# A change to a kernel

A Trainium2 kernel in raw Bass. Each change is traced through the code before it is run; then its result is given, and at the end why.

## The inputs

The reference program's inputs, by name, type and shape:

~~~text
x: float32 [16, 128, 256]
cond_2048: float32 [16, 256]
L0_cond_Wq: float32 [128, 128]
L0_cond_Wo: float32 [128, 128]
L1_cond_ada_w: float32 [256, 1536]
L1_cond_ada_b: float32 [1536]
L1_cond_qkv_w: float32 [256, 6144]
L1_cond_qkv_b: float32 [6144]
L1_cond_out_w: float32 [2048, 256]
L1_cond_out_b: float32 [256]
L1_cond_ffn_w1: float32 [256, 1024]
L1_cond_ffn_b1: float32 [1024]
L1_cond_ffn_w2: float32 [1024, 256]
L1_cond_ffn_b2: float32 [256]
~~~

## The kernel

This version passes the check below. Parts that the changes do not touch are left out, as marked.

~~~python
from contextlib import ExitStack
import concourse.bass as bass
from concourse import mybir
ALU = mybir.AluOpType
ACT = mybir.ActivationFunctionType
F32 = mybir.dt.float32
F32R = mybir.dt.float32r
I32 = mybir.dt.int32
AX_X = mybir.AxisListType.X
P = 128
B, T, DIM = 16, 128, 256
NH, DK = 8, 16
UNITS = B // 2 * 4
NEG = -1e30
H, DH = 16, 128
KT = DIM // P
# ... lines 17 to 20 left out
NG = B // GB
GT = GB * T
HP = 32
ROWS_ONE = 48
BIASES = 12 + KT + MC + KT + 3 * H
EPS = 1e-6
QKV_COLS = KT * 3 * INNER
CHUNK = 1024
# ... lines 29 to 33 left out
def wait(eng, sem, value):
    if not isinstance(value, int) or value > 0:
        eng.wait_ge(sem, value)
def build(nc, x, cond, Wq, Wo, ada_w, ada_b, qkv_w, qkv_b, out_w, out_b, ffn_w1, ffn_b1, ffn_w2, ffn_b2, consts, out):
    top = ExitStack()
    def sem(name):
        return top.enter_context(nc.semaphore(name))
    def sb(ctx, name, shape, dt=F32):
        return ctx.enter_context(nc.sbuf_tensor(name, shape, dt))
    with top:
        X = sb(top, "X", [P, B, DIM])
        w_hi = sb(top, "w_hi", [P, QKV_COLS], F32R)
        w_lo = sb(top, "w_lo", [P, QKV_COLS], F32R)
        cst = sb(top, "cst", [P, C_ID + P])
        ada = sb(top, "ada", [P, 12, B])
        gb1 = sb(top, "gb1", [P, KT, B])
        gb2 = sb(top, "gb2", [P, KT, B])
# ... lines 51 to 56 left out
        psum.append(top.enter_context(nc.psum_tensor("pair", [P, 2, 512], F32)))
        ring = top.enter_context(nc.psum_tensor("ring", [P, 4, 512], F32))
        banks = psum[0:2] + [psum[2][:, i, :] for i in range(2)] + [ring[:, i, :] for i in range(4)]
        norm1 = Norm(sem, sb, top, "one")
        dve_n1, pe_n1 = sem("dve_n1"), sem("pe_n1")
        first_block(nc, sem, sb, x, cond, Wq, Wo, ada_w, ada_b, qkv_w, qkv_b, out_b, ffn_b1, ffn_b2,
                    consts, X, w_hi, w_lo, cst, ada, gb1, gb2, bias, qkvb, qb_s, adab, ob, b2, ident, psum, ring,
                    norm1, dve_n1, pe_n1)
        kept = nc.dram_tensor("kept", (B, T, DIM), F32).ap()
        saved, act_x2, dve_x2, pe_f1 = (sem(n) for n in ("saved", "act_x2", "dve_x2", "pe_f1"))
        norm2 = Norm(sem, sb, top, "two")
        x2f = sb(top, "x2f", [P, KT, B * T])
        wo_hi = sb(top, "wo_hi", [P, H * DIM], F32R)
        wo_lo = sb(top, "wo_lo", [P, H * DIM], F32R)
        attention(nc, sem, sb, kept, saved, norm1, dve_n1, pe_n1, norm2, X, w_hi, w_lo, wo_hi, wo_lo, ada, gb1, qkvb,
                  qb_s, ident, banks, out_w, ffn_w1, ffn_w2, x2f, act_x2, dve_x2, pe_f1)
        ffn(nc, sem, sb, kept, norm2, x2f, act_x2, dve_x2, pe_f1, X, w_hi, w_lo, wo_hi, wo_lo, ada, gb2, b1, ident,
            banks, out)
class Norm:
    def __init__(self, sem, sb, ctx, tag):
# ... lines 77 to 84 left out
        self.act_sums, self.act_squares = sem(f"act_sums_{tag}"), sem(f"act_squares_{tag}")
        self.linked = sem(f"linked_{tag}")
def transposed(nc, ident, xn, half, bank):
    for k in range(KT):
# ... lines 89 to 92 left out
def row_sums(nc, norm, X, g, junk):
    for b in range(GB):
        last = nc.scalar.activation(junk(b), X[:, bass.ds(g * GB + b, 1), :].rearrange("p o d -> p (o d)"), ACT.Identity,
                                    accum_out=norm.sums[:, b:b + 1])
    last.then_inc(norm.act_sums, 1)
def row_means(dve, norm, g):
    wait(dve, norm.act_sums, g + 1)
    dve.tensor_scalar(norm.mean[:, :], norm.sums[:, :], -1.0 / DIM, None, ALU.mult).then_inc(norm.linked, 1)
def row_squares(nc, act, norm, X, g, junk):
    wait(act, norm.linked, g * LINKS + 1)
    nc.scalar.copy(norm.taken[:, :], norm.mean[:, 0:1])
    for b in range(GB):
        last = nc.scalar.activation(junk(b), X[:, bass.ds(g * GB + b, 1), :].rearrange("p o d -> p (o d)"), ACT.Square,
                                    bias=norm.mean[:, b:b + 1], accum_out=norm.squares[:, b:b + 1])
    last.then_inc(norm.act_squares, 1)
def deviations(dve, norm, g):
    wait(dve, norm.act_squares, g + 1)
    dve.tensor_scalar(norm.var[:, :], norm.squares[:, :], 1.0 / DIM, EPS, ALU.mult, ALU.add).then_inc(norm.linked, 1)
    wait(dve, norm.linked, g * LINKS + 2)
    dve.tensor_scalar(norm.half[:, :], norm.var[:, :], -0.5, None, ALU.mult)
    dve.tensor_scalar(norm.rst[:, :].bitcast(I32), norm.var[:, :].bitcast(I32), -0.5, 1597463007.0,
                      ALU.mult, ALU.add).then_inc(norm.linked, 1)
    wait(dve, norm.linked, g * LINKS + 3)
    for i in range(3):
        dve.tensor_tensor(norm.work[:, :], norm.rst[:, :], norm.rst[:, :], ALU.mult).then_inc(norm.linked, 1)
        wait(dve, norm.linked, g * LINKS + 4 + 3 * i)
        dve.tensor_tensor(norm.work[:, :], norm.work[:, :], norm.half[:, :], ALU.mult).then_inc(norm.linked, 1)
        wait(dve, norm.linked, g * LINKS + 5 + 3 * i)
        dve.scalar_tensor_tensor(norm.rst[:, :], norm.work[:, :], 1.5, norm.rst[:, :], ALU.add,
                                 ALU.mult).then_inc(norm.linked, 1)
        wait(dve, norm.linked, g * LINKS + 6 + 3 * i)
def normal_rows(dve, norm, xn, X, g):
    for b in range(GB):
        last = dve.tensor_scalar(xn(b), X[:, bass.ds(g * GB + b, 1), :].rearrange("p o d -> p (o d)"),
                                 norm.mean[:, b:b + 1], norm.rst[:, b:b + 1], ALU.add, ALU.mult)
    return last
def first_block(nc, sem, sb, x, cond, Wq, Wo, ada_w, ada_b, qkv_w, qkv_b, out_b, ffn_b1, ffn_b2,
                consts, X, w_hi, w_lo, cst, ada, gb1, gb2, bias, qkvb, qb_s, adab, ob, b2, ident, psum, ring,
                norm1, dve_n1, pe_n1):
# ... lines 132 to 137 stand in the diff
        wT = sb(ctx, "wT", [P, 2, P])
        wq_h = sb(ctx, "wq_h", [P, P], F32R)
        wq_l = sb(ctx, "wq_l", [P, P], F32R)
        identr = sb(ctx, "identr", [P, P], F32R)
        cndT = sb(ctx, "cndT", [P, KT, B])
        mb = sb(ctx, "mb", [P, 2, 512])
        rows = sb(ctx, "rows", [B, 2, DIM])
        xm = sb(ctx, "xm", [P, 512])
        xh = sb(ctx, "xh", [P, 512], F32R)
        xl = sb(ctx, "xl", [P, 512], F32R)
        qh = sb(ctx, "qh", [P, 512], F32R)
        ql = sb(ctx, "ql", [P, 512], F32R)
        QS = sb(ctx, "QS", [P, 2, 4, 512], F32R)
        KS = sb(ctx, "KS", [P, 2, 4, 512], F32R)
        mx = sb(ctx, "mx", [P, 4, 2], F32R)
        pt = sb(ctx, "pt", [P, 2, 2, 2, 512])
        V = sb(ctx, "V", [P, 2, 4, NH, HP])
        late = sb(ctx, "late", [P, 2048])
        rin = sb(ctx, "rin", [P, 2, 2 * NH])
        stage = sb(ctx, "stage", [P, 2, CHUNK])
        oT = late[:, 0:1024].rearrange("p (b n) -> p b n", b=2)
        ctxs = late[:, 1024:1536].rearrange("p (i n) -> p i n", i=4)
        ctxT = late[:, 1536:2048]
        first = pt[:, 0, :, :, :].rearrange("p a s n -> p (a s n)")
        wqo = first[:, 0:2 * P].rearrange("p (i n) -> p i n", i=2)
# ... lines 163 to 174 stand in the diff
        act_set, dve_set, set_done, pool_set, pe_wT, pe_ada, ada_done = (sem(n) for n in (
            "act_set", "dve_set", "set_done", "pool_set", "pe_wT", "pe_ada", "ada_done"))
        pool_m, pool_x, pe_q, act_q1, dve_ql, pe_v, act_v = (sem(n) for n in (
            "pool_m", "pool_x", "pe_q1", "act_q1", "dve_ql", "pe_v", "act_v"))
        pe_s, dve_max, pe_sh, act_exp, pe_pv = (sem(n) for n in ("pe_s", "dve_max", "pe_sh", "act_exp", "pe_pv"))
        act_o, pe_oT, dve_rin, dve_ctx, pe_ctxT, act_ctxT, pe_out, dve_x, act_hi, pool_lo = (sem(n) for n in (
# ... lines 181 to 186 stand in the diff
            g, r = divmod(n - lag, 4)
            return g if r == 0 and 0 <= g < NGR else None
# ... lines 189 to 257 stand in the diff
                        if c < CHUNKS:
                            weights(c)
            @block.gpsimd
            def _(pool):
# ... lines 262 to 268 stand in the diff
                    wait(pool, pool_m, 2 * g + 1)
                    wait(pool, pe_q, g)
                    pool.tensor_copy(xh[:, :], xm[:, :]).then_inc(pool_m, 1)
# ... lines 272 to 291 stand in the diff
                def project(g):
                    wait(pe, pool_x, g + 1)
                    wait(pe, act_v, max(g - 1, min(g, 1)))
                    if g == 2:
                        pe.wait_ge(act_q1, 2)
                        pe.wait_ge(dve_ql, 2)
                    products(nc, vbank[:, :], lambda k: wq_h[:, :], lambda k: wq_l[:, :], lambda k: xh[:, :],
                             lambda k: xl[:, :], True, True, range(1)).then_inc(pe_q, 1)
                def values(g):
                    taken = min(g + 2, NGR) if g else 1
                    wait(pe, act_q1, taken)
                    wait(pe, dve_ql, taken)
                    for bk in range(4):
                        last = nc.tensor.matmul(vbank[:, bk * P:(bk + 1) * P],
                                                X[:, 2 * g + bk // 2, bk % 2 * P:(bk % 2 + 1) * P], wT[:, 0, :],
                                                start=True, stop=True)
                    last.then_inc(pe_v, 1)
                def modulations(part):
                    for m in range(3 * part, 3 * part + 3):
                        for k in range(KT):
                            last = nc.tensor.matmul(tbank[:, m * B:(m + 1) * B], aw[k][:, m * P:(m + 1) * P],
                                                    cndT[:, k, :], start=(k == 0), stop=(k == KT - 1))
                    last.then_inc(pe_ada, 1)
# ... lines 315 to 321 stand in the diff
                            r = slice(64 * s, 64 * s + ROWS_ONE + 1)
                            k0 = b * 256 + kt * P
                            last = nc.tensor.matmul(ring[:, 2 * b + s, kt * 256:kt * 256 + 256],
                                                    KS[r, g % 2, j, k0:k0 + P], QS[r, g % 2, j, b * 256:b * 256 + 256],
                                                    start=(kt == 0), stop=True, skip_group_check=True)
                            if kt == 1:
                                last.then_inc(pe_s, 1)
                def shift(n, b):
                    for s in range(2):
                        wait(pe, dve_max, 4 * n + 2 * b + s + 1)
                        for qt in range(2):
                            out = ring[:, 2 * b + s, :].rearrange("p (k q) -> p k q", k=2)[:, :, qt * P:(qt + 1) * P]
                            last = nc.tensor.matmul(out, mx[:, 2 * b + s, qt:qt + 1].to_broadcast([P, P]),
                                                    identr[:, None, :].to_broadcast([P, 2, P]),
                                                    start=False, stop=True, skip_group_check=True)
                        last.then_inc(pe_sh, 1)
                def pv(n, kt):
                    g, j = divmod(n, 4)
                    col = j % 2 * 256
                    for b in range(2):
                        for s in range(2):
                            row = (2 * s + b) * HP
                            last = nc.tensor.matmul(O[row:row + HP, j // 2, col:col + 256],
                                                    V[:, g % 2, b * 2 + kt, 2 * j + s, :],
                                                    pt[:, n % 2, b, s, kt * 256:kt * 256 + 256],
                                                    start=(kt == 0), stop=(kt == 1))
# ... lines 348 to 354 stand in the diff
                    last = nc.tensor.transpose(tbank[:, 256 + k * B:256 + (k + 1) * B], cnd[:, k * P:(k + 1) * P],
                                               ident[0:B, 0:B])
                last.then_inc(pe_wT, 1)
                pe.wait_ge(act_set, 1)
                pe.wait_ge(dve_set, 1)
                project(0)
                values(0)
                project(1)
# ... lines 363 to 375 stand in the diff
                        g = tail_of(n, 5 + t)
                        if g is not None:
                            wait(pe, act_o, 2 * g + t + 1)
                            if t == 0:
                                wait(pe, dve_x, g)
                                if g == 0:
                                    pe.wait_ge(ada_done, 1)
                            else:
                                wait(pe, dve_ctx, 2 * g + 1)
                            for qt in range(2):
                                for jj in range(2):
                                    last = nc.tensor.transpose(tbank[:, (2 * qt + jj) * P:(2 * qt + jj + 1) * P],
# ... lines 388 to 398 left out
                        nc.tensor.matmul(tbank[:, :], wT[:, 1, :], ctxT, start=True, stop=True).then_inc(pe_out, 1)
                    if n % 4 == 2 and n // 4 + 2 < NGR:
                        project(n // 4 + 2)
                    if n % 4 == 3 and n // 4 + 1 < NGR:
                        values(n // 4 + 1)
                    if 0 <= n - 1 < UNITS:
                        if (n - 1) % 4 == 0:
                            wait(pe, act_v, (n - 1) // 4 + 1)
                        if (n - 1) % 2 == 0:
                            wait(pe, act_o, (n - 1) // 2 - 1)
                        wait(pe, act_exp, 4 * n)
                        pv(n - 1, 0)
# ... lines 411 to 418 stand in the diff
                        pe.wait_ge(dve_n1, 1)
                        pe.wait_ge(act_exp, 4 * UNITS)
                        for half in range(2):
# ... lines 422 to 427 stand in the diff
                nc.scalar.copy(wq_h[:, :], tbank[:, 0:P]).then_inc(act_set, 1)
                def queries(g):
                    wait(act, pe_q, g + 1)
                    if g:
                        act.wait_ge(l_qd[(g - 1) % 2], LG * ((g - 1) // 2 + 1))
                    nc.scalar.copy(qh[:, :], vbank[:, :]).then_inc(act_q1, 1)
                def values(g):
                    wait(act, pe_v, g + 1)
                    if g == 0:
                        act.wait_ge(pool_set, 1)
                    nc.scalar.copy(V[:, g % 2, :, :, 0:DK],
                                   vbank[:, :].rearrange("p (k h d) -> p k h d", k=4, h=NH)).then_inc(act_v, 1)
                def exponentials(n, b):
# ... lines 441 to 444 left out
                    for s in range(2):
                        wait(act, pe_sh, 4 * n + 2 * b + s + 1)
                        nc.scalar.activation(pt[:, n % 2, b, s, :], ring[:, 2 * b + s, :], ACT.Exp,
                                             scale=DK ** -0.5).then_inc(act_exp, 1)
                def sums(g, half):
# ... lines 450 to 454 left out
                    nc.scalar.copy(oT[:, half, :], O[:, half, :]).then_inc(act_o, 1)
# ... lines 456 to 458 left out
                for n in range(LAST + 1):
                    if 0 <= n - 1 < UNITS:
                        exponentials(n - 1, 1)
                    if n % 4 == 2 and n // 4 + 2 < NGR:
                        queries(n // 4 + 2)
                    g = tail_of(n, 4)
                    if g is not None:
                        sums(g, 0)
                    g = tail_of(n, 5)
                    if g is not None:
                        sums(g, 1)
                    g = tail_of(n, 7)
                    if g is not None:
                        wait(act, pe_ctxT, g + 1)
# ... lines 473 to 482 stand in the diff
                        act.wait_ge(pool_x, NGR)
                        act.wait_ge(l_q[(NGR - 1) % 2], LQ * (NGR // 2))
                        act.wait_ge(dve_x, 2)
                        row_sums(nc, norm1, X, 0, normal)
                    if n == UNITS - 3:
                        row_squares(nc, act, norm1, X, 0, normal)
            @block.vector
            def _(dve):
                count = [0]
                def chain(ins):
                    count[0] += 1
# ... lines 494 to 500 left out
                        wait(dve, pe_s, 4 * n + 2 * b + s + 1)
                        dve.tensor_reduce(mx[:, 2 * b + s, :], ring[:, 2 * b + s, :].rearrange("p (k q) -> p k q", k=2),
                                          AX_X, ALU.max, negate=True).then_inc(dve_max, 1)
                def modulated():
                    dve.wait_ge(pe_ada, 4)
                    chain(dve.tensor_copy(bias[:, :], tbank[:, 12 * B:12 * B + BIASES]))
                    chain(dve.tensor_tensor(ada[:, :, :], tbank[:, 0:12 * B].rearrange("p (m b) -> p m b", m=12),
                                            adab[:, :, None].to_broadcast([P, 12, B]), ALU.add))
                    chain(dve.tensor_scalar(ada[:, 2:4, :], ada[:, 2:4, :], 1.0, None, ALU.add))
                    chain(dve.tensor_scalar(ada[:, 8:10, :], ada[:, 8:10, :], 1.0, None, ALU.add))
                    chain(dve.tensor_tensor(gb1[:, :, :], ada[:, 4:6, :], ob[:, :, None].to_broadcast([P, KT, B]),
                                            ALU.mult))
# ... lines 513 to 518 stand in the diff
                dve.tensor_copy(cndT[:, :, :], tbank[:, 256:256 + KT * B].rearrange("p (k n) -> p k n", k=KT))
                dve.tensor_copy(wT[:, :, :], tbank[:, 0:256].rearrange("p (i n) -> p i n", i=2)).then_inc(dve_set, 1)
                low(0)
                low(1)
                for n in range(LAST + 1):
                    if n < UNITS:
                        maxima(n, 0)
                    if n == 1:
                        modulated()
                    if n % 4 == 2 and n // 4 + 2 < NGR:
                        low(n // 4 + 2)
                    for t in range(2):
                        g = tail_of(n, 5 + t)
                        if g is not None:
                            wait(dve, pe_oT, 2 * g + t + 1)
                            ov = tbank[:, :].rearrange("p (h d) -> p h d", d=HP)
                            dve.reciprocal(rin[:, t, :], ov[:, :, DK]).then_inc(dve_rin, 1)
# ... lines 536 to 539 left out
                            for b in range(2):
                                last = dve.tensor_tensor(
                                    ctxs[:, 2 * b:2 * b + 2, 64 * t:64 * t + 64].rearrange("p q (y e) -> p q y e", y=4),
                                    ov_b[:, :, :, b, 0:DK], rin_b[:, :, :, b, None].to_broadcast([P, 2, 4, DK]),
                                    ALU.mult)
                            last.then_inc(dve_ctx, 1)
                    g = tail_of(n, 8)
                    if g is not None:
                        wait(dve, pe_out, g + 1)
                        xg = X[:, 2 * g:2 * g + 2, :]
                        dve.tensor_tensor(xg, tbank[:, :].rearrange("p (b d) -> p b d", b=2), xg,
                                          ALU.add).then_inc(dve_x, 1)
# ... lines 552 to 555 left out
                    if n == UNITS:
                        deviations(dve, norm1, 0)
                        normal_rows(dve, norm1, normal, X, 0).then_inc(dve_n1, 1)
def products(nc, bank, w_hi, w_lo, x_hi, x_lo, start, stop, ks):
    terms = [(w, x, k) for k in ks for w, x in ((w_hi, x_hi), (w_hi, x_lo), (w_lo, x_hi))]
# ... lines 561 to 563 left out
def split_input(w_hi, w_lo):
    return [w[:, X2_COL:X2_COL + KT * B * T].rearrange("p (k t) -> p k t", k=KT) for w in (w_hi, w_lo)]
def hidden(nc, bank, w_hi, w_lo, gn, cn):
    x2 = split_input(w_hi, w_lo)
    return products(nc, bank[:, :],
                    lambda k: w_hi[:, FFN_BLOCKS[k] + cn * P:FFN_BLOCKS[k] + (cn + 1) * P],
                    lambda k: w_lo[:, FFN_BLOCKS[k] + cn * P:FFN_BLOCKS[k] + (cn + 1) * P],
                    lambda k: x2[0][:, k, bass.ds(gn * GT, GT)],
                    lambda k: x2[1][:, k, bass.ds(gn * GT, GT)], True, True, range(KT))
def attention(nc, sem, sb, kept, saved, norm1, dve_n1, pe_n1, norm2, X, w_hi, w_lo, wo_hi, wo_lo, ada, gb1, qkvb,
# ... lines 574 to 577 left out
    with ExitStack() as ctx:
        x1f = sb(ctx, "x1f", [P, KT, GT])
        x1h = sb(ctx, "x1h", [P, KT, GT], F32R)
        x1l = sb(ctx, "x1l", [P, KT, GT], F32R)
# ... lines 582 to 588 left out
        yg = sb(ctx, "yg", [P, KT, GT])
# ... lines 590 to 595 left out
        (act_x1, dve_x1, pe_q, act_q, pe_k, act_k, pe_vv, dve_v, pe_sc, dve_mx, act_ex, dve_ri, pool_p, pe_pt, dve_pt,
         pe_o, act_oh, dve_ol, pe_y, act_y, dve_y, pe_yt, dve_xa, act_m1, dve_m1, dve_n2, pe_n2,
         act_m2, dve_m2, l_ffn, act_fhi, pool_flo, l_wo, act_wo, pool_wo) = (sem(n) for n in (
# ... lines 599 to 603 left out
        def run(eng, step):
# ... lines 605 to 607 left out
            with eng.Fori(1, NG - 1) as g:
# ... lines 609 to 621 left out
        with nc.Block() as block:
            @block.sync
            def _(sp):
                sp.dma_start(kept.rearrange("b p d -> p b d"), X[:, :, :]).then_inc(saved, 16)
                w2 = ffn_w2.rearrange("(c p) n -> p c n", p=P)
                outw_v = out_w.rearrange("(h p) n -> p h n", p=P)
                for i in range(8):
                    if i:
                        sp.wait_ge(pool_wo, i)
                    sp.dma_start(raw[:, :].rearrange("p (h n) -> p h n", h=2), outw_v[:, 2 * i:2 * i + 2, :]
                                 ).then_inc(l_wo, 16)
                sp.wait_ge(pool_wo, 8)
                for i in range(8):
                    if i:
                        sp.wait_ge(pool_flo, i)
                    k, half = divmod(i, 2)
                    if k < KT:
                        sp.dma_start(raw[:, :], ffn_w1[k * P:(k + 1) * P, half * 512:half * 512 + 512]
                                     ).then_inc(l_ffn, 16)
                    else:
                        c = (i - 2 * KT) * 2
                        sp.dma_start(raw[:, :].rearrange("p (c n) -> p c n", n=DIM), w2[:, c:c + 2, :]
                                     ).then_inc(l_ffn, 16)
            @block.tensor
            def _(pe):
                pe.wait_ge(act_m1, 1)
                pe.wait_ge(dve_m1, 1)
                def project(bank, part, hd):
                    def w(t):
                        return lambda k: t[:, k * 3 * INNER + part * INNER + hd * DH:
                                           k * 3 * INNER + part * INNER + (hd + 1) * DH]
                    return products(nc, bank[:, :], w(w_hi), w(w_lo), lambda k: x1h[:, k, :], lambda k: x1l[:, k, :],
                                    True, True, range(KT))
                def step(g, h):
# ... lines 656 to 669 left out
                    if isinstance(g, int) and g == NG and h == 0:
                        hidden(nc, Kb, w_hi, w_lo, 0, 1).then_inc(pe_f1, 1)
                    if n is not None:
# ... lines 673 to 675 left out
                        for b in range(GB):
                            t = slice(b * T, (b + 1) * T)
# ... lines 678 to 693 left out
                    if isinstance(g, int) and g == NG - 1 and h == H - 1:
# ... lines 695 to 697 left out
                        hidden(nc, Qb, w_hi, w_lo, 0, 0).then_inc(pe_f1, 1)
                    if h in (2, 3) and group(g - 1):
# ... lines 700 to 703 left out
                        for b in range(2):
                            for d in range(KT):
# ... lines 706 to 715 left out
                    if nxt is not None:
                        project(Kb, 1, hn).then_inc(pe_k, 1)
                        wait(pe, dve_v, nxt)
                        for i in range(2):
                            b = 2 * (hn % 2) + i
                            c0 = 2 * INNER + hn // 2 * 2 * DH
                            last = products(nc, Vb[:, i * 2 * DH:(i + 1) * 2 * DH],
                                            lambda k: x1h[:, k, b * T:(b + 1) * T],
                                            lambda k: x1l[:, k, b * T:(b + 1) * T],
                                            lambda k: w_hi[:, k * 3 * INNER + c0:k * 3 * INNER + c0 + 2 * DH],
                                            lambda k: w_lo[:, k * 3 * INNER + c0:k * 3 * INNER + c0 + 2 * DH],
                                            True, True, range(KT))
                        last.then_inc(pe_vv, 1)
                    if prev is not None:
# ... lines 730 to 736 left out
                        for d in range(KT):
# ... lines 738 to 743 left out
            def _(act):
                def modulate(dst, b0, scale, shift, done, bank=Tb):
                    for k in range(KT):
                        for b in range(2):
                            last = nc.scalar.activation(dst(k, b), bank[:, (2 * k + b) * P:(2 * k + b + 1) * P],
# ... lines 749 to 753 left out
                def step(g, h):
                    n, prev, nxt = unit(g, h, 0), unit(g, h, -1), unit(g, h, 1)
                    hn = (h + 1) % H
                    if h == H - 1 and group(g + 1):
# ... lines 758 to 760 left out
                        nc.scalar.copy(x1h[:, :, :], x1f[:, :, :]).then_inc(act_x1, 1)
# ... lines 762 to 768 left out
                    if isinstance(g, int) and g == NG - 1 and h == H - 1:
                        act.wait_ge(pe_vv, UN)
                        act.wait_ge(dve_m2, NG - 1)
                        nc.scalar.copy(split_input(w_hi, w_lo)[0][:, :, 0:GT], x2f[:, :, 0:GT]).then_inc(act_x2, 1)
# ... lines 773 to 801 left out
                    if group(g) and group(g + 1):
                        if h == N1[0] - 4:
                            if group(g - 1):
                                wait(act, pe_yt, 2 * g)
                            row_sums(nc, norm1, X, g + 1, xn)
                        if h == N1[0] - 3:
                            row_squares(nc, act, norm1, X, g + 1, xn)
                    if group(g) and group(g - 1):
                        if h == N2[0] - 4:
# ... lines 811 to 813 left out
                            row_sums(nc, norm2, X, g - 1, xn)
                        if h == N2[0] - 3:
                            row_squares(nc, act, norm2, X, g - 1, xn)
                    if isinstance(g, int) and (g == -1 or (g == 0 and h < 7)):
                        i = h + 1 if g == 0 else 0
                        act.wait_ge(l_wo, 16 * (i + 1))
                        nc.scalar.copy(wo_hi[:, i * 512:(i + 1) * 512], raw[:, :]).then_inc(act_wo, 1)
                    if isinstance(g, int) and g == NG - 1 and h >= H - 8:
# ... lines 822 to 826 left out
                        nc.scalar.copy(w_hi[:, c0:c0 + 512], raw[:, :]).then_inc(act_fhi, 1)
                run(act, step)
            @block.vector
            def _(dve):
                def modulate(dst, b0, scale, shift, done):
                    for k in range(KT):
                        for b in range(2):
                            last = dve.tensor_scalar(dst(k, b), Tb[:, (2 * k + b) * P:(2 * k + b + 1) * P],
                                                     ada[:, scale + k, bass.ds(b0 + b, 1)],
                                                     ada[:, shift + k, bass.ds(b0 + b, 1)], ALU.mult, ALU.add)
# ... lines 837 to 839 left out
                def step(g, h):
# ... lines 841 to 849 left out
                    if h == 1 and group(g - 1):
                        wait(dve, pe_y, H * g)
                        for b in range(GB):
                            last = dve.tensor_scalar(yg[:, 1, b * T:(b + 1) * T], Yb[1][:, b * T:(b + 1) * T],
                                                     ada[:, 5, bass.ds((g - 1) * GB + b, 1)],
                                                     gb1[:, 1, bass.ds((g - 1) * GB + b, 1)], ALU.mult, ALU.add)
                        last.then_inc(dve_y, 1)
                    if n is not None:
# ... lines 858 to 860 left out
                        if isinstance(g, int) and g == NG - 1 and h == H - 1:
                            dve.wait_ge(act_x2, 1)
                            x2 = split_input(w_hi, w_lo)
# ... lines 864 to 867 left out
                    if prev is not None:
                        wait(dve, act_oh, prev + 1)
                        dve.scalar_tensor_tensor(ol[:, :], Ob[:, :], qkvb[:, 2, (h - 1) % H:(h - 1) % H + 1],
                                                 oh[:, :].bitcast(F32), ALU.add, ALU.subtract).then_inc(dve_ol, 1)
# ... lines 872 to 878 left out
                    if h in (2, 3) and group(g - 1):
# ... lines 880 to 882 left out
                        xg = X[:, bass.ds((g - 1) * GB + 2 * (h - 2), 2), :]
                        dve.tensor_tensor(xg, Tb[:, :].rearrange("p (b d) -> p b d", b=2), xg,
                                          ALU.add).then_inc(dve_xa, 1)
# ... lines 886 to 889 left out
                    if group(g) and group(g + 1):
# ... lines 891 to 894 left out
                        if h == N1[0] - 1:
                            normal_rows(dve, norm1, xn, X, g + 1).then_inc(dve_n1, 1)
                    if group(g) and group(g - 1):
# ... lines 898 to 901 left out
                        if h == N2[0] - 1:
                            normal_rows(dve, norm2, xn, X, g - 1).then_inc(dve_n2, 1)
                run(dve, step)
            @block.gpsimd
            def _(pool):
                def step(g, h):
                    n = unit(g, h, 0)
                    if n is not None:
                        wait(pool, dve_ri, n + 1)
                        pool.tensor_tensor(probs[:, h % 2, :, :], probs[:, h % 2, :, :],
                                           rinv[:, h % 2, :, None].to_broadcast([P, GB, T]),
                                           ALU.mult).then_inc(pool_p, 1)
# ... lines 914 to 919 left out
                    if isinstance(g, int) and g == NG - 1 and h >= H - 8:
# ... lines 921 to 923 left out
                        pool.tensor_tensor(w_lo[:, c0:c0 + 512], raw[:, :], w_hi[:, c0:c0 + 512].bitcast(F32),
                                           ALU.subtract).then_inc(pool_flo, 1)
                run(pool, step)
def ffn(nc, sem, sb, kept, norm2, x2f, act_x2, dve_x2, pe_f1, X, w_hi, w_lo, wo_hi, wo_lo, ada, gb2, b1, ident, banks,
# ... lines 928 to 930 left out
    x2 = split_input(w_hi, w_lo)
    hid = [w[:, 0:4 * GT].rearrange("p (s t) -> p s t", s=4) for w in (wo_hi, wo_lo)]
    with ExitStack() as ctx:
        hf = sb(ctx, "hf", [P, 2, GT])
        yg = sb(ctx, "yg2", [P, KT, GT])
        xk = sb(ctx, "xk", [P, B, DIM])
# ... lines 937 to 939 left out
        l_xk = sem("l_xk")
        dve_n, pe_n, act_m, dve_m = (sem(n) for n in ("dve_n", "pe_n", "act_m", "dve_m"))
        act_g, act_hh, dve_hl, pe_f2, act_y2, dve_y2, pe_y2t, dve_xo, stored = (
            sem(n) for n in ("act_g", "act_hh", "dve_hl", "pe_f2", "act_y2", "dve_y2",
                             "pe_y2t", "dve_xo", "stored"))
        def run(eng, step):
# ... lines 946 to 949 left out
            with eng.Fori(1, NG - 1) as g:
# ... lines 951 to 963 left out
        with nc.Block() as block:
            @block.tensor
            def _(pe):
                def step(g, c):
# ... lines 968 to 970 left out
                    if nxt is not None and not (isinstance(g, int) and g == -1):
# ... lines 972 to 974 left out
                        hidden(nc, Hb[c % 2], w_hi, w_lo, gn, cn).then_inc(pe_f1, 1)
                    if m is not None:
# ... lines 977 to 980 left out
                        for d in range(KT):
                            c0 = FFN_BLOCKS[KT + c // 4] + c % 4 * DIM + d * P
                            last = products(nc, Yb[d][:, :], lambda k: w_hi[:, c0:c0 + P],
                                            lambda k: w_lo[:, c0:c0 + P], lambda k: hid[0][:, c % 4, :],
                                            lambda k: hid[1][:, c % 4, :], c == 0, c == MC - 1, range(1))
                        last.then_inc(pe_f2, 1)
                    if c == 1 and group(g - 1):
                        wait(pe, act_y2, g)
                        wait(pe, dve_y2, g)
                        for b in range(GB):
                            for d in range(KT):
# ... lines 992 to 995 left out
                    if isinstance(g, int) and g == 0 and c == 7:
                        pe.wait_ge(dve_n, 1)
                        for b in range(GB):
                            for k in range(KT):
# ... lines 1000 to 1004 left out
            def _(act):
                def split(g):
                    nc.scalar.copy(x2[0][:, :, bass.ds(g * GT, GT)], x2f[:, :, bass.ds(g * GT, GT)]
                                   ).then_inc(act_x2, 1)
                def step(g, c):
# ... lines 1010 to 1017 left out
                    if nxt is not None:
# ... lines 1019 to 1024 left out
                        nc.scalar.copy(hid[0][:, cn % 4, :], hf[:, c % 2, :]).then_inc(act_hh, 1)
                    if isinstance(g, int) and g == 0 and c == 1:
                        row_sums(nc, norm2, X, NG - 1, xn)
                    if isinstance(g, int) and g == 0 and c == 2:
                        row_squares(nc, act, norm2, X, NG - 1, xn)
                    if isinstance(g, int) and g == 0 and c == 7:
                        act.wait_ge(pe_n, 1)
                        for b in range(GB):
                            t0 = (NG - 1) * GT + b * T
                            last = nc.scalar.activation(x2f[:, 0, t0:t0 + T], Nb[0][:, b * T:(b + 1) * T],
                                                        ACT.Identity, bias=ada[:, 6, B - GB + b:B - GB + b + 1],
                                                        scale=ada[:, 8, B - GB + b:B - GB + b + 1])
# ... lines 1037 to 1043 left out
            def _(dve):
# ... lines 1045 to 1049 left out
                def step(g, c):
                    if c == 0 and group(g - 1):
                        wait(dve, pe_f2, MC * g)
                        for b in range(GB):
                            last = dve.tensor_scalar(yg[:, 1, b * T:(b + 1) * T], Yb[1][:, b * T:(b + 1) * T],
                                                     ada[:, 11, bass.ds((g - 1) * GB + b, 1)],
                                                     gb2[:, 1, bass.ds((g - 1) * GB + b, 1)], ALU.mult, ALU.add)
# ... lines 1057 to 1063 left out
                    if c == 1 and group(g - 1):
                        wait(dve, pe_y2t, g)
                        for i in range(2):
                            xg = X[:, bass.ds((g - 1) * GB + 2 * i, 2), :]
                            last = dve.tensor_tensor(xg, Tb[i][:, :].rearrange("p (b d) -> p b d", b=2), xg, ALU.add)
# ... lines 1069 to 1071 left out
                    if isinstance(g, int) and g == 0:
# ... lines 1073 to 1076 left out
                        if c == 6:
                            normal_rows(dve, norm2, xn, X, NG - 1).then_inc(dve_n, 1)
                        if c == 7:
                            dve.wait_ge(pe_n, 1)
                            for b in range(GB):
                                t0 = (NG - 1) * GT + b * T
                                last = dve.tensor_scalar(x2f[:, 1, t0:t0 + T], Nb[1][:, b * T:(b + 1) * T],
                                                         ada[:, 9, B - GB + b:B - GB + b + 1],
                                                         ada[:, 7, B - GB + b:B - GB + b + 1], ALU.mult, ALU.add)
                            last.then_inc(dve_m, 1)
                    if c == 2 and group(g):
                        dve.wait_ge(l_xk, 16)
                        xg = X[:, bass.ds(g * GB, GB), :]
                        dve.tensor_tensor(xg, xk[:, bass.ds(g * GB, GB), :], xg, ALU.add)
                run(dve, step)
            @block.sync
            def _(sp):
                sp.dma_start(xk[:, :, :], kept.rearrange("b p d -> p b d")).then_inc(l_xk, 16)
                for g in range(NG):
                    sp.wait_ge(dve_xo, g + 1)
                    sp.dma_start(out[g * GB:(g + 1) * GB].rearrange("b p d -> p b d"),
                                 X[:, g * GB:(g + 1) * GB, :]).then_inc(stored, 16)
                sp.wait_ge(stored, 16 * NG)
# ... lines 1100 to 1102 left out
def constants(np):
# ... lines 1104 to 1106 left out
    for r in (0, 64):
        c[r + DK:r + 2 * DK, C_AQ] = -1.0
        c[r + 2 * DK:r + 3 * DK, C_AK] = -1.0
        one = r + ROWS_ONE
        c[one:one + 2, C_BH] = c[one:one + 2, C_AQ] = c[one:one + 2, C_AK] = 1.0
        c[one, C_CA], c[one, C_CB] = -NEG * DK ** 0.5, NEG * DK ** 0.5
        c[one + 1, C_RA], c[one + 1, C_CA], c[one + 1, C_CB] = 0.0, 0.0, 1.0
    return c
def kernel(**inputs):
# ... lines 1116 to 1121 left out
    for name in _INS:
        a = _np.ascontiguousarray(inputs[name])
        arrays[f"in_{name}_dram"] = a
        args.append(nc.dram_tensor(f"in_{name}_dram", a.shape, _mybir.dt.from_np(a.dtype), kind="ExternalInput").ap())
    arrays["stack_constants"] = constants(_np)
    args.append(nc.dram_tensor("stack_constants", (P, C_ID + P), F32, kind="ExternalInput").ap())
    out = nc.dram_tensor("out_dram", (B, T, DIM), F32, kind="ExternalOutput").ap()
# ... lines 1129 to 1131 left out
~~~

## The check

Each version is built for the chip and then run in the instruction-level simulator with its race detector on. The run must end, and the outputs must be finite and agree with the reference within bounds. A version can fail by a data race, a semaphore race, a deadlock, NaN or inf, wrong values, a read of memory that it has not written, or a refusal by the build. The simulator fills memory that was never written with NaN and refuses most reads of bytes that still belong to an earlier tile.

## Change 1, to the kernel above

~~~diff
--- before.py
+++ after.py
@@ -132,6 +132,7 @@
     NGR = UNITS // 4
     LAST = 4 * (NGR - 1) + 8
     LQ, LG = 10 * 16, 3 * 16
+    SPLIT0 = 4
     vbank, tbank = psum[0], psum[1]
     O = psum[2]
     with ExitStack() as ctx:
@@ -163,12 +164,12 @@
         cnd = first[0:B, 512:512 + DIM]
         bias_rows = first[0:BIASES, 1024:1024 + P]
         aw = [late[:, 0:6 * DIM], pt[:, 1, :, :, :].rearrange("p a s n -> p (a s n)")[:, 0:6 * DIM]]
-        l_cst, l_small, l_w, l_x0, l_x1, l_x, l_ada = (sem(n) for n in (
-            "l_cst", "l_small", "l_w", "l_x0", "l_x1", "l_x", "l_ada"))
+        l_cst, l_small, l_w, l_ada = (sem(n) for n in ("l_cst", "l_small", "l_w", "l_ada"))
         l_mb = [sem("l_mb0"), sem("l_mb1")]
         l_q = [sem("l_q0"), sem("l_q1")]
         l_qd = [sem("l_qd0"), sem("l_qd1")]
-        l_nb, pool_nb = sem("l_nb"), sem("pool_nb")
+        l_nb, dve_rows, l_cnd, l_head = (sem(n) for n in ("l_nb", "dve_rows", "l_cnd", "l_head"))
+        l_xp = [sem("l_xp0"), sem("l_xp1")]
         qd = nc.dram_tensor("qd", (2, NH, 3, DK, 512), F32).ap()
         rowd = nc.dram_tensor("rowd", (2, B, DIM), F32).ap()
         l_st = [sem("l_st0"), sem("l_st1")]
@@ -181,6 +182,12 @@
             "act_o", "pe_oT", "dve_rin", "dve_ctx", "pe_ctxT", "act_ctxT", "pe_out", "dve_x", "act_hi", "pool_lo"))
         qkv_v = qkv_w.rearrange("(k p) n -> p k n", p=P)
         CHUNKS = QKV_COLS // CHUNK
+        def pair(eng, g):
+            src = cond[2 * g:2 * g + 2, :].rearrange("b d -> (b d)").partition_broadcast(P)
+            eng.dma_start(X[:, 2 * g:2 * g + 2, :], x[2 * g:2 * g + 2].rearrange("b p d -> p b d")).then_inc(l_xp[g % 2], 16)
+            eng.dma_start(mb[:, g % 2, :], src).then_inc(l_mb[g % 2], 16)
+        def rows_in(g):
+            return (6 * 16 if g % 2 == 0 else LQ) + LQ * (g // 2)
         def normal(b):
             return mb[:, b // 2, b % 2 * DIM:(b % 2 + 1) * DIM]
         def tail_of(n, lag):
@@ -189,69 +196,60 @@
         with nc.Block() as block:
             @block.sync
             def _(sp):
-                def mask(g):
-                    wait(sp, pool_x, g - 1)
-                    src = cond[2 * g:2 * g + 2, :].rearrange("b d -> (b d)").partition_broadcast(P)
-                    sp.dma_start(mb[:, g % 2, :], src).then_inc(l_mb[g % 2], 16)
+                def pool_free(g):
+                    sp.wait_ge(pool_x, g - 1)
                 def gather(g):
                     q = qd[g % 2]
                     if g >= 2:
-                        sp.wait_ge(l_q[g % 2], LQ * (g // 2))
+                        sp.wait_ge(l_q[g % 2], rows_in(g - 2))
                     sp.wait_ge(act_q1, g + 1)
                     for c in (0, 2):
                         sp.dma_start(q[:, c], qh[:, :].bitcast(F32)).then_inc(l_qd[g % 2], 16)
                     sp.wait_ge(dve_ql, g + 1)
                     sp.dma_start(q[:, 1], ql[:, :].bitcast(F32)).then_inc(l_qd[g % 2], 16)
-                def spread(g):
+                def mask_rows(g, landed):
                     wait(sp, pe_s, 16 * (g - 1))
                     for dst, src in ((QS, rowd[0]), (KS, rowd[1])):
                         row = src[2 * g:2 * g + 2, :].rearrange("(o b) d -> o (b d)", o=1)
                         for s in range(2):
                             r = 64 * s + ROWS_ONE
                             sp.dma_start(dst[r:r + 1, g % 2, :, :].bitcast(F32),
-                                         row[:, None, :].to_broadcast([1, 4, 512])).then_inc(l_q[g % 2], 16)
+                                         row[:, None, :].to_broadcast([1, 4, 512])).then_inc(landed, 16)
+                def spread(g, units, landed):
                     v = qd[g % 2].rearrange("(j s) c d n -> s (c d) j n", s=2)
                     sp.wait_ge(l_qd[g % 2], LG * (g // 2 + 1))
                     for s in range(2):
                         for dst, r, c, n in ((KS, 0, 1, 2), (KS, 2, 0, 1), (QS, 0, 0, 3)):
                             r = 64 * s + r * DK
-                            sp.dma_start(dst[r:r + n * DK, g % 2, :, :].bitcast(F32),
-                                         v[s, DK * c:DK * (c + n)]).then_inc(l_q[g % 2], 16)
+                            sp.dma_start(dst[r:r + n * DK, g % 2, units, :].bitcast(F32),
+                                         v[s, DK * c:DK * (c + n), units]).then_inc(landed, 16)
                 def weights(c):
                     if c >= 2:
                         sp.wait_ge(pool_lo, 2 * (c - 1))
                     k, n = divmod(c, 3 * INNER // CHUNK)
                     sp.dma_start(stage[:, c % 2, :], qkv_v[:, k, n * CHUNK:(n + 1) * CHUNK]).then_inc(l_st[c % 2], 16)
-                sp.dma_start(X[:, 0:2, :], x[0:2].rearrange("b p d -> p b d")).then_inc(l_x0, 16)
-                mask(0)
+                pair(sp, 0)
                 sp.dma_start(wqo[:, 0, :], Wq).then_inc(l_w, 16)
                 sp.dma_start(cst[:, :], consts).then_inc(l_cst, 16)
-                sp.dma_start(cnd, cond).then_inc(l_w, 16)
-                sp.dma_start(wqo[:, 1, :], Wo).then_inc(l_w, 16)
-                mask(1)
-                sp.dma_start(X[:, 2:4, :], x[2:4].rearrange("b p d -> p b d")).then_inc(l_x1, 16)
-                for k in range(KT):
-                    sp.dma_start(aw[k], ada_w[k * P:(k + 1) * P, :]).then_inc(l_ada, 16)
-                sp.wait_ge(pool_nb, 1)
+                sp.wait_ge(dve_rows, 1)
                 sp.dma_start(rowd.rearrange("t b d -> b t d"), rows[:, :, :]).then_inc(l_nb, 16)
+                sp.wait_ge(l_nb, 16)
+                mask_rows(0, l_head)
                 gather(0)
-                row = 0
-                for src in (ada_b, out_b, ffn_b1, ffn_b2, qkv_b):
-                    n = src.shape[0] // P
-                    sp.dma_start(bias_rows[row:row + n, :], src.rearrange("(n p) -> n p", p=P)).then_inc(l_small, 16)
-                    row += n
-                sp.wait_ge(l_nb, 16)
-                spread(0)
-                sp.dma_start(X[:, 4:B, :], x[4:B].rearrange("b p d -> p b d")).then_inc(l_x, 16)
-                mask(2)
+                spread(0, slice(0, 2), l_head)
+                spread(0, slice(2, 4), l_q[0])
                 gather(1)
+                pool_free(2)
+                pair(sp, 2)
                 weights(0)
                 weights(1)
                 for g in range(NGR):
                     if g + 1 < NGR:
-                        spread(g + 1)
+                        mask_rows(g + 1, l_q[(g + 1) % 2])
+                        spread(g + 1, slice(0, 4), l_q[(g + 1) % 2])
                     if g + 3 < NGR:
-                        mask(g + 3)
+                        pool_free(g + 3)
+                        pair(sp, g + 3)
                     if g + 2 < NGR:
                         gather(g + 2)
                     for c in (2 * g + 2, 2 * g + 3):
@@ -262,7 +260,7 @@
                 def masked(g):
                     wait(pool, pool_x, g)
                     wait(pool, l_mb[g % 2], 16 * (g // 2 + 1))
-                    pool.wait_ge((l_x0, l_x1, l_x)[min(g, 2)], 16)
+                    pool.wait_ge(l_xp[g % 2], 16 * (g // 2 + 1))
                     pool.tensor_tensor(xm[:, :].rearrange("p (b d) -> p b d", b=2), X[:, 2 * g:2 * g + 2, :],
                                        mb[:, g % 2, :].rearrange("p (b d) -> p b d", b=2),
                                        ALU.mult).then_inc(pool_m, 1)
@@ -272,20 +270,18 @@
                     wait(pool, pool_m, 2 * g + 2)
                     pool.tensor_tensor(xl[:, :], xm[:, :], xh[:, :].bitcast(F32), ALU.subtract).then_inc(pool_x, 1)
                 masked(0)
-                pool.wait_ge(l_w, 48)
-                pool.tensor_copy(rows[:, 0, :], cnd)
-                pool.tensor_scalar(rows[:, 1, :], cnd, -NEG * DK ** 0.5, NEG * DK ** 0.5, ALU.mult, ALU.add).then_inc(pool_nb, 1)
                 pool.memset(V[:, :, :, :, DK + 1:HP], 0.0)
                 pool.memset(V[:, :, :, :, DK:DK + 1], 1.0).then_inc(pool_set, 1)
                 masked(1)
                 for n in range(UNITS):
                     if n % 4 == 0 and n // 4 + 2 < NGR:
                         masked(n // 4 + 2)
-                    if n < 2 * CHUNKS:
-                        wait(pool, act_hi, n + 1)
-                        pool.tensor_tensor(w_lo[:, n * 512:(n + 1) * 512],
-                                           stage[:, n // 2 % 2, n % 2 * 512:n % 2 * 512 + 512],
-                                           w_hi[:, n * 512:(n + 1) * 512].bitcast(F32),
+                    i = n - SPLIT0
+                    if 0 <= i < 2 * CHUNKS:
+                        wait(pool, act_hi, i + 1)
+                        pool.tensor_tensor(w_lo[:, i * 512:(i + 1) * 512],
+                                           stage[:, i // 2 % 2, i % 2 * 512:i % 2 * 512 + 512],
+                                           w_hi[:, i * 512:(i + 1) * 512].bitcast(F32),
                                            ALU.subtract).then_inc(pool_lo, 1)
             @block.tensor
             def _(pe):
@@ -315,7 +311,12 @@
                 def scores(n, b):
                     g, j = divmod(n, 4)
                     if j == 0 and b == 0:
-                        pe.wait_ge(l_q[g % 2], LQ * (g // 2 + 1))
+                        if g == 0:
+                            pe.wait_ge(l_head, LQ)
+                        else:
+                            pe.wait_ge(l_q[g % 2], rows_in(g))
+                    if g == 0 and j == 2 and b == 0:
+                        pe.wait_ge(l_q[0], rows_in(0))
                     wait(pe, act_exp, 4 * (n - 1) + 2 * b + 2)
                     for kt in range(2):
                         for s in range(2):
@@ -348,7 +349,8 @@
                     if kt == 1:
                         last.then_inc(pe_pv, 1)
                 pe.wait_ge(l_cst, 16)
-                pe.wait_ge(l_w, 48)
+                pe.wait_ge(l_w, 32)
+                pe.wait_ge(l_cnd, 16)
                 for i in range(2):
                     nc.tensor.transpose(tbank[:, i * P:(i + 1) * P], wqo[:, i, :], ident)
                 for k in range(KT):
@@ -363,13 +365,11 @@
                 pe.wait_ge(l_small, 80)
                 nc.tensor.transpose(tbank[:, 12 * B:12 * B + BIASES], bias_rows, ident[0:BIASES, 0:BIASES])
                 pe.wait_ge(l_ada, 32)
-                modulations(0)
-                modulations(1)
+                for part in range(4):
+                    modulations(part)
                 for n in range(LAST + 1):
                     if n < UNITS:
                         scores(n, 0)
-                    if n == 0:
-                        modulations(2)
                     if 0 <= n - 1 < UNITS:
                         shift(n - 1, 1)
                     for t in range(2):
@@ -411,8 +411,6 @@
                     if n < UNITS:
                         shift(n, 0)
                         scores(n, 1)
-                    if n == 0:
-                        modulations(3)
                     if 0 <= n - 1 < UNITS:
                         pv(n - 1, 1)
                     if n == UNITS + 1:
@@ -422,6 +420,16 @@
                             transposed(nc, ident, normal, half, (vbank, ring[:, 0, :])[half]).then_inc(pe_n1, 1)
             @block.scalar
             def _(act):
+                act.dma_start(cnd, cond).then_inc(l_cnd, 16)
+                act.dma_start(wqo[:, 1, :], Wo).then_inc(l_w, 16)
+                pair(act, 1)
+                for k in range(KT):
+                    act.dma_start(aw[k], ada_w[k * P:(k + 1) * P, :]).then_inc(l_ada, 16)
+                row = 0
+                for src in (ada_b, out_b, ffn_b1, ffn_b2, qkv_b):
+                    n = src.shape[0] // P
+                    act.dma_start(bias_rows[row:row + n, :], src.rearrange("(n p) -> n p", p=P)).then_inc(l_small, 16)
+                    row += n
                 act.wait_ge(l_cst, 16)
                 nc.scalar.copy(identr[:, :], ident)
                 act.wait_ge(pe_wT, 1)
@@ -473,10 +481,11 @@
                         nc.scalar.copy(ctxT, tbank[:, :]).then_inc(act_ctxT, 1)
                     if n % 4 == 3 and n // 4 + 1 < NGR:
                         values(n // 4 + 1)
-                    if n < 2 * CHUNKS:
-                        wait(act, l_st[n // 2 % 2], 16 * (n // 4 + 1))
-                        nc.scalar.copy(w_hi[:, n * 512:(n + 1) * 512],
-                                       stage[:, n // 2 % 2, n % 2 * 512:n % 2 * 512 + 512]).then_inc(act_hi, 1)
+                    i = n - SPLIT0
+                    if 0 <= i < 2 * CHUNKS:
+                        wait(act, l_st[i // 2 % 2], 16 * (i // 4 + 1))
+                        nc.scalar.copy(w_hi[:, i * 512:(i + 1) * 512],
+                                       stage[:, i // 2 % 2, i % 2 * 512:i % 2 * 512 + 512]).then_inc(act_hi, 1)
                     if n < UNITS:
                         exponentials(n, 0)
                     if n == UNITS - 4:
@@ -513,6 +522,10 @@
                     chain(dve.tensor_tensor(gb2[:, :, :], ada[:, 10:12, :], b2[:, :, None].to_broadcast([P, KT, B]),
                                             ALU.mult))
                     dve.tensor_scalar(qb_s[:, :], qkvb[:, 0, :], SC, None, ALU.mult).then_inc(ada_done, 1)
+                dve.wait_ge(l_cnd, 16)
+                dve.tensor_copy(rows[:, 0, :], cnd)
+                dve.tensor_scalar(rows[:, 1, :], cnd, -NEG * DK ** 0.5, NEG * DK ** 0.5, ALU.mult,
+                                  ALU.add).then_inc(dve_rows, 1)
                 dve.wait_ge(pe_wT, 1)
                 dve.wait_ge(act_set, 1)
                 dve.tensor_tensor(wq_l[:, :], tbank[:, 0:P], wq_h[:, :].bitcast(F32), ALU.subtract)
~~~

### Trace

1. The diff, hunk by hunk.
 - Constants: `SPLIT0 = 4`.
 - Semaphores: `l_x0/l_x1/l_x/pool_nb` go; `dve_rows`, `l_cnd`, `l_head`, `l_xp[2]` come.
 - Helpers: `pair` loads one X pair and one `mb` half; `rows_in` gives an `l_q` target.
 - Sync: X is loaded by pairs; `mask_rows` is split from `spread`; group 0 is spread in two halves, counted on `l_head` and `l_q[0]`; the bias, ada, cond and Wo loads leave.
 - Pool: waits `l_xp`; the `rows` arithmetic leaves; the `w_lo` split runs four units later.
 - Tensor: `scores` waits `l_head` or `rows_in`; start waits are `l_w` 32 and `l_cnd` 16; all four `modulations` precede the loop.
 - Scalar: issues the moved DMAs first; the `w_hi` split is shifted by four.
 - Vector: builds `rows` from `cnd`.

2. Numbers. UNITS = 32, NGR = 8, LAST = 36, LQ = 160, LG = 48. INNER is in lines left out; H * DH = 2048 gives QKV_COLS 12288 and CHUNKS 12, so 24 split pieces. With the shift they run at n = 4..27, inside Pool's `range(UNITS)`.

3. Do the spread counts add up? `mask_rows(0, l_head)` issues 2 x 2 = 4 DMAs and `spread(0, slice(0, 2), l_head)` issues 2 x 3 = 6, so `l_head` ends at 160 = LQ. The second half gives `l_q[0]` 6 x 16 = 96 = `rows_in(0)`. Group 2 adds 160: 256 = `rows_in(2)`. Group 1 gives 160 = `rows_in(1)`; group 7 gives 640, which equals Scalar's unchanged `LQ * (NGR // 2)`. Every wait asks for the full total, so no partial DMA count can pass it.

4. Can `l_q[0] >= 96` be met by group 2's increments? `mask_rows(2, ...)` runs at loop g = 1 behind `wait(sp, pe_s, 16)`. Each unit gives four `pe_s`, so 16 means scores of units 0..3 are done, and the PE's wait at n = 2 lies before those. `gather(2)`, the other waiter, stands earlier on the same sync queue. Increments and waits are ordered.

5. Does unit 0 or 1 read QS/KS not yet landed? `KS[r, g % 2, j, ...]` and `QS[r, g % 2, j, ...]` take only unit j, over 49 rows: 48 from `spread`, one from `mask_rows`. Units 0 and 1 lie in `slice(0, 2)`, counted on `l_head`; the mask row for all four units is there too. Units 2 and 3 follow `pe.wait_ge(l_q[0], rows_in(0))` at j == 2. The slice shapes match: `v[s, rows, units]` is rows x 2 x 512 on both sides.

6. `gather(2)` overwrites `qd[0]`, but waits only `l_q[0] >= 96`; the first half of spread(0), counted on `l_head`, also read `qd[0]`. Is that WAR in DRAM open? `gather(2)` also has `sp.wait_ge(act_q1, 3)`. That third increment comes from `queries(2)`, behind `wait(act, pe_q, 3)`; the third `pe_q` is `project(2)` at PE n = 2, after `scores(0, 0)` executed `pe.wait_ge(l_head, LQ)` on the same queue. The first half has therefore landed, through the chain l_head, pe_q, act_q1. It closes, transitively.

7. X and `mb` by pairs. `masked(g)` waits `l_xp[g % 2]` and `l_mb[g % 2]` at 16*(g//2+1). pair(0) and pair(2) share `l_xp[0]`; pair(2) stands behind `pool_free(2)`: pool_x >= 1, so masked(0) has passed its wait at 16. pair(1) is on Scalar, pair(3) on sync behind pool_x >= 2, so masked(1) is done. Last trip: g = 4 issues pair(7) behind pool_x >= 6; masked(7) waits 64 on `l_xp[1]`, four DMAs. The `mb` half being overwritten was last read by masked(g-2), finished at pool_x >= g-1.

8. Who else reads X early? `values(g)` needs act_q1 >= min(g+2, 8), or 1 for g = 0; that implies pe_q and pool_x of at least g+1, hence pair g is loaded. `row_sums` at n = 28 waits pool_x 8 and dve_x 2. No read outruns its pair.

9. `rows` on Vector. `cnd` is loaded on Scalar with `l_cnd`; Vector waits 16, and so does the PE. The two Vector instructions are independent, and the second increments `dve_rows`; the Trainium skill (TensorE page) gives VectorE a strict FIFO queue, so `rows[:, 0]` is written before the increment. Both are SBUF fp32 ops with immediates, legal there. Sync waits `dve_rows`, stores to `rowd`, then waits `l_nb` 16 before `mask_rows` reads it.
 The bytes of `cnd` lie in `pt[:, 0]`, overwritten by `exponentials(0, 0)`. That waits `pe_sh`, whose shift waits `dve_max`, which Vector issues after the `rows` ops.

10. Other moved loads. `l_w` gets 16 from sync and 16 from Scalar; 32 needs both. `l_small` has 5 x 16 = 80, `l_ada` 32; the PE waits both. Scalar's DMAs wait on nothing, and the Trainium skill's DMA page lists ACT as an HWDGE issuer. Pool lost `l_w` 48, but reads `cnd` no more.

11. `modulations(2)` and `(3)` now run early. They write tbank columns below 192; columns 192 on hold the bias transpose. Earlier readers of tbank finished by `act_set` and `dve_set`, which the PE waited on. Each k pair is consecutive, so a start clearing the bank's bits breaks no open group. `aw[0]` in `late` and `aw[1]` in `pt[:, 1]` are read sooner than before, ahead of `sums` and `exponentials(1)`. Vector's `modulated` waits pe_ada 4; the PE returns to tbank only after `ada_done`. No bank is shared at once.

12. Deadlock from the shift? At loop g = k sync waits for pool_lo up to 2*(2k+2) = 4k+4, that is piece i = 4k+3, at n = 4k+7. For k = 0, n = 7: Scalar's pieces 0..3 use chunks 0 and 1, issued before the loop. Units 4..7 need spread(1), masked(3) at n = 4 needs pair(3), queries(3) at n = 6 needs gather(2); all are issued in trip 0 ahead of `weights(3)`. values(2) at n = 7 needs act_q1 4, reached at n = 6. Middle trip k = 2: sync waits pool_lo 12, n = 15; units 12..15 need spread(3), masked(5) needs pair(5), queries(5) needs gather(4), each ahead in that trip. Last weights, k = 4: chunk 11 waits pool_lo 20, piece 19 at n = 23, while spread(5), pair(7) and gather(6) are out. No cycle.

13. Start-up order: gather(0) needs dve_rows, which needs only `l_cnd`. queries(1) needs gather(0). gather(1) needs queries(1), whose project(1) needs pair(1) from Scalar. pair(2) follows; masked(2) wants it only then. The lines calling the first `queries` and the head of `low` are left out, but those counts did not change. Stage reuse: `weights(c)` waits pool_lo 2(c-1), covering both pieces of chunk c-2.

14. Names: the printed users of the removed semaphores are all rewritten, and the net growth is one semaphore. Weighing: no fault stands. The riskiest new access is gather(2)'s rewrite of `qd[0]`, closed by `sp.wait_ge(act_q1, g + 1)` through `project(2)` behind `pe.wait_ge(l_head, LQ)`. The forecast is a pass.

Verdict before the run: it passes the check (chance of passing: 88 in 100).

### Result

The version passed the check. It also gave the right result on a Trainium2 chip.

## Why change 1 passed

A near version failed with a semaphore race:

~~~text
SemaphoreRace: PE (I-423) waits for semaphore $111 l_q0 >= 64, which can be met by SP (I-59) (incremented it to 16), SP (I-60) (incremented it to 32), SP (I-61) (incremented it to 48), SP (I-62) (incremented it to 64) and also by SP (I-78) (incremented it to 112), SP (I-79) (incremented it to 128), SP (I-80) (incremented it to 144), SP (I-81) (incremented it to 160): on hardware the wait may pass after either.
~~~

From that version to this one (the hunks that bear on the fault; one other is left out):

~~~diff
--- before.py
+++ after.py
@@ -187,4 +187,6 @@
             eng.dma_start(X[:, 2 * g:2 * g + 2, :], x[2 * g:2 * g + 2].rearrange("b p d -> p b d")).then_inc(l_xp[g % 2], 16)
             eng.dma_start(mb[:, g % 2, :], src).then_inc(l_mb[g % 2], 16)
+        def rows_in(g):
+            return (6 * 16 if g % 2 == 0 else LQ) + LQ * (g // 2)
         def normal(b):
             return mb[:, b // 2, b % 2 * DIM:(b % 2 + 1) * DIM]
@@ -206,5 +208,5 @@
                     sp.wait_ge(dve_ql, g + 1)
                     sp.dma_start(q[:, 1], ql[:, :].bitcast(F32)).then_inc(l_qd[g % 2], 16)
-                def mask_rows(g):
+                def mask_rows(g, landed):
                     wait(sp, pe_s, 16 * (g - 1))
                     for dst, src in ((QS, rowd[0]), (KS, rowd[1])):
@@ -213,5 +215,5 @@
                             r = 64 * s + ROWS_ONE
                             sp.dma_start(dst[r:r + 1, g % 2, :, :].bitcast(F32),
-                                         row[:, None, :].to_broadcast([1, 4, 512])).then_inc(l_q[g % 2], 16)
+                                         row[:, None, :].to_broadcast([1, 4, 512])).then_inc(landed, 16)
                 def spread(g, units, landed):
                     v = qd[g % 2].rearrange("(j s) c d n -> s (c d) j n", s=2)
@@ -233,5 +235,5 @@
                 sp.dma_start(rowd.rearrange("t b d -> b t d"), rows[:, :, :]).then_inc(l_nb, 16)
                 sp.wait_ge(l_nb, 16)
-                mask_rows(0)
+                mask_rows(0, l_head)
                 gather(0)
                 spread(0, slice(0, 2), l_head)
@@ -244,5 +246,5 @@
                 for g in range(NGR):
                     if g + 1 < NGR:
-                        mask_rows(g + 1)
+                        mask_rows(g + 1, l_q[(g + 1) % 2])
                         spread(g + 1, slice(0, 4), l_q[(g + 1) % 2])
                     if g + 3 < NGR:
@@ -311,8 +313,9 @@
                     if j == 0 and b == 0:
                         if g == 0:
-                            pe.wait_ge(l_head, 6 * 16)
-                        wait(pe, l_q[g % 2], 4 * 16 if g == 0 else LQ * (g // 2 + 1))
+                            pe.wait_ge(l_head, LQ)
+                        else:
+                            pe.wait_ge(l_q[g % 2], rows_in(g))
                     if g == 0 and j == 2 and b == 0:
-                        pe.wait_ge(l_q[0], LQ)
+                        pe.wait_ge(l_q[0], rows_in(0))
                     wait(pe, act_exp, 4 * (n - 1) + 2 * b + 2)
                     for kt in range(2):
~~~

The easiest place to break was the count on `l_q[0]`. Group 0's rows are now spread in two halves, and the tensor engine waits between them.

In the near version the four mask-row DMAs counted on `l_q[g % 2]`, and the tensor engine waited for `4 * 16` there. The second half's six DMAs counted on the same semaphore, and none of the issuer's waits in between (`act_q1`, `dve_ql`, `l_qd`) counted the increments of those four or came after the tensor engine's wait. The message shows it: SP (I-59) to (I-62) bring `l_q0` to 64, and SP (I-78) to (I-81) are listed as able to meet the same wait. DMAs may finish in another order than issued, so 64 did not say which had landed.

Here `mask_rows(0, l_head)` and `spread(0, slice(0, 2), l_head)` put 4 + 6 = 10 DMAs on `l_head`, and `pe.wait_ge(l_head, LQ)` asks for all 160. The second half alone counts on `l_q[0]`, and `rows_in(0)` is its full 96. Group 2's increments on `l_q[0]` come only after `wait(sp, pe_s, 16 * (g - 1))` with g = 2, which follows the tensor engine's wait. The rule, that a wait must be met by one set of increments, comes from the message; the DMA page agrees that one semaphore shared by DMAs in flight can pass early.

The trace in hindsight. The forecast was right. Steps 3 and 4 decided it: full totals only, and group 2's increments behind `pe_s` 16. Recounted: 160 on `l_head`, 96, 256 and 640 on `l_q[0]`/`l_q[1]` as stated hold. The near version fails step 3's test, that every wait asks for the full total. Step 6 is right that act_q1 of 3 closes the reuse of `qd[0]`.

Step 14 ranks that reuse first, while the near version's fault sat at step 3's count; both were closed. Step 12's trips recount: piece 4k+3 falls at n = 4k+7. Steps 2 and 13 touch left-out lines, the value of `INNER` and the first `queries`; the result settles those doubts. One detail of step 9 is wrong: of the two Vector instructions only the `tensor_scalar` takes immediates, the `tensor_copy` has none; the verdict does not rest on it.

To carry over. When a batch of DMAs is split so that a consumer can start on part of it, check that each wait asks for the full total of the DMAs it counts on its semaphore, and that the next increments to it are issued only after that wait or after those DMAs have landed.
